# A change to a kernel

A Trainium2 kernel in raw Bass. Each change is traced through the code before it is run; then its result is given, and at the end why.

## The inputs

From the reference program:

~~~python
kernel_name = 'mk_flamingo_gated_d1_seqx_r4_173a1c'
~~~

The reference program's inputs, by name, type and shape:

~~~text
x: float32 [2, 1024, 256]
ctx_1024: float32 [2, 154, 256]
mask_BxS2_bf1: bool [2, 154]
g_xattn: float32 [1]
g_ffn: float32 [1]
L0_xattn_Wq: float32 [256, 256]
L0_xattn_bq: float32 [256]
L0_xattn_Wk: float32 [256, 256]
L0_xattn_bk: float32 [256]
L0_xattn_Wv: float32 [256, 256]
L0_xattn_bv: float32 [256]
L0_xattn_Wo: float32 [256, 256]
L0_xattn_bo: float32 [256]
L0_ffn_Wg: float32 [256, 8]
L0_ffn_W1: float32 [8, 256, 1024]
L0_ffn_b1: float32 [8, 1024]
L0_ffn_W2: float32 [8, 1024, 256]
L0_ffn_b2: float32 [8, 256]
~~~

## The kernel

This version passes the check below. Parts that the changes do not touch are left out, as marked.

~~~python
from contextlib import ExitStack
import concourse.bass as bass
import numpy as np
from concourse import mybir
P = 128
F32, F16, I32, U8 = mybir.dt.float32, mybir.dt.float16, mybir.dt.int32, mybir.dt.uint8
ALU = mybir.AluOpType
ACT = mybir.ActivationFunctionType
AX_X = mybir.AxisListType.X
N_HEADS = 16
TOP_K = 2
EPS = 1e-5
RSQRT_MAGIC = 0x5F3759DF
MASKED = -10000.0
TILES_PER_UNIT = 2
def build(nc, x, ctx, mask, g_xattn, g_ffn, wq, bq, wk, bk, wv, bv, wo, bo, wg, w1, b1, w2, b2, out):
    B, L, D = x.shape
    S = ctx.shape[1]
    E = wg.shape[1]
    F = w1.shape[2]
    N = B * L
    T = N // P
    HD = D // N_HEADS
    VC = 32
    B2_ROWS = 33
    KC = D // P
    NPAIR = N_HEADS // 2
    UT = TILES_PER_UNIT * P
    U = N // UT
# ... lines 30 to 33 left out
    NT = (N * TOP_K + E * (P - 1)) // P
    TAB = (NT + 7) // 8 * 8
# ... lines 36 to 51 left out
    with es:
        def sb(name, shape, dt=F32):
            return es.enter_context(nc.sbuf_tensor(name, shape, dt))
        def sem(name):
            return es.enter_context(nc.semaphore(name))
        X_late = sb("X_late", [P, T - 4, D])
# ... lines 58 to 64 left out
        Z, neg_half = sb("Z", [P, T, E]), sb("neg_half", [P, 6])
# ... lines 66 to 69 left out
        with ExitStack() as es_setup:
# ... lines 71 to 81 left out
            stats1 = sb("stats1", [P, T, 6])
            var1 = sb("var1", [P, T])
# ... lines 84 to 92 left out
        with ExitStack() as es_tail:
# ... lines 94 to 102 left out
            with ExitStack() as es_attn:
# ... lines 104 to 113 left out
                mv1, rstd1 = sb("mv1", [P, T, 2]), sb("rstd1", [P, T])
# ... lines 115 to 117 left out
            with ExitStack() as es_route:
                es = es_route
                ahead = sb("ahead", [P, T, E, E], F16)
                sig, gate_rows, rank = sb("sig", [P, T, E]), sb("gate_rows", [P, T, E]), sb("rank", [P, T, E])
                chosen16, chosen = sb("chosen16", [P, T * E], F16), sb("chosen", [P, TOP_K, T, E])
                sb("first_ranks_end", [P, 8192 - 2048 - 3 * 512 - 256 - 1024], U8)
                at_place, tab_rhs = sb("at_place", [P, TOP_K * T, P], F16), sb("tab_rhs", [P, TOP_K * T, TAB], F16)
                before, ones = sb("before", [P, P], F16), sb("ones", [P, P], F16)
                iota_slot, iota_tile = sb("iota_slot", [P, P], F16), sb("iota_tile", [P, TAB], F16)
                token_no, spare_row = sb("token_no", [P, TOP_K * T]), sb("spare_row", [P, 1])
# ... lines 128 to 134 stand in the diff
                expert_f = sb("expert_f", [1, TAB])
            es = outer
        xg = [sb(f"xg{i}", [P, D + E]) for i in range(3)]
        gate_sel = [sb(f"gate_sel{i}", [P, E]) for i in range(3)]
# ... lines 139 to 142 left out
        bank = [es.enter_context(nc.psum_tensor(f"bank{i}", [P, 512], F32)) for i in range(8)]
        XT_BANKS, Y_BANKS, H_BANKS = bank[4:6], bank[6:8], bank[0:4]
        K_BANKS, V_BANKS = bank[6:8], (bank[3], bank[2])
        S2_BANKS, PV_BANKS, A_BANK, Q_BANK, S1_BANKS = bank[0:2], bank[2:4], bank[4], bank[5], bank[6:8]
        x_loaded = [sem(f"x_loaded{u}") for u in range(U)]
        ctx_loaded, mask_loaded, kq_bias_loaded, bias_loaded = (sem(n) for n in ("ctx_loaded", "mask_loaded", "kq_bias_loaded", "bias_loaded"))
        wk_loaded, wq_loaded, wv_loaded, wo_loaded = (sem(f"{n}_loaded") for n in ("wk", "wq", "wv", "wo"))
        kst_zeroed, ident_zeroed, consts_made, select_made = sem("kst_zeroed"), sem("ident_zeroed"), sem("consts_made"), sem("select_made")
        mask_row_made, mask_row_landed, tanh_made = sem("mask_row_made"), sem("mask_row_landed"), sem("tanh_made")
        ctx_turned, ctxT0_made, ctxT1_made = sem("ctx_turned"), sem("ctxT0_made"), sem("ctxT1_made")
        w_turned, wT_made, b1_turned, b1_made = sem("w_turned"), sem("wT_made"), sem("b1_turned"), sem("b1_made")
        kv_filled, kv_made, mask_made = sem("kv_filled"), sem("kv_made"), sem("mask_made")
        kst_sp_landed, kst_pool_landed = sem("kst_sp_landed"), sem("kst_pool_landed")
        v_made, ctx_late_made, kst_late_made = sem("v_made"), sem("ctx_late_made"), sem("kst_late_made")
        bo_gated = sem("bo_gated")
        dve_step = sem("dve_step")
        ln1_done, x_biased = sem("ln1_done"), sem("x_biased")
        moments1_made, var1_made, rstd1_made = sem("moments1_made"), sem("var1_made"), sem("rstd1_made")
        neg_half_made, v_zeroed = sem("neg_half_made"), sem("v_zeroed")
        moments_made, var_made, rstd_made = sem("moments_made"), sem("var_made"), sem("rstd_made")
        pv_evac = sem("pv_evac")
        a_filled, a_evac, q_filled, q_high, q_free = sem("a_filled"), sem("a_evac"), sem("q_filled"), sem("q_high"), sem("q_free")
        qst_landed = [sem(f"qst_landed{i}") for i in range(3)]
        max_landed = [sem(f"max_landed{i}") for i in range(3)]
        s1_filled, rowmax_done, negmax_done = sem("s1_filled"), sem("rowmax_done"), sem("negmax_done")
        s2_filled, exp_done, pv_done = sem("s2_filled"), sem("exp_done"), sem("pv_done")
        x2_done, ln2_done = sem("x2_done"), sem("ln2_done")
        xn2_stored = sem("xn2_stored")
        consts2_made = sem("consts2_made")
# ... lines 172 to 178 stand in the diff
        gate_weighed, gate_picked = sem("gate_weighed"), sem("gate_picked")
        b2_zeroed, b2_loaded, b2_high, b2_made, x2_stored = sem("b2_zeroed"), sem("b2_loaded"), sem("b2_high"), sem("b2_made"), sem("x2_stored")
        gathered = [sem(f"gathered{i}") for i in range(3)]
        xt_filled, xh_made, xl_made = sem("xt_filled"), sem("xh_made"), sem("xl_made")
        h_filled, gelu_done, hh_made, hl_made = sem("h_filled"), sem("gelu_done"), sem("hh_made"), sem("hl_made")
        h_used, y_made, scattered = sem("h_used"), sem("y_made"), sem("scattered")
        def x_unit(u):
            return X_early[:, 2 * u:2 * u + 2, :] if u < 2 else X_late[:, 2 * u - 4:2 * u - 2, :]
        ITEMS = NPAIR + 2
        FRAMES = range(U + 2)
        def live(u):
            return 0 <= u < U
        A_USES = [("xT", 0), ("xT", 1), ("maxT", 0), ("xT", 2)]
        A_USES += [(k, u + d) for u in FRAMES for k, d in (("xn2T", -2), ("outT", -1), ("attnT", -1), ("maxT", 1), ("xT", 3)) if live(u + d) and (k, u + d) != ("outT", U - 1)]
        Q_USES = [("q", 0), ("q", 1), ("q", 2)]
# ... lines 194 to 201 stand in the diff
        KST_SP, KST_POOL = 16 * 8, 16 * 16
        def item_heads(i):
            return ("pair", i - 1 - i // 5) if i % 5 else ("late", i // 5)
        chunks = [(w1[e, k * P:(k + 1) * P, :], *(W1[:, v, e, k * F * 2:(k + 1) * F * 2].bitcast(F16) for v in range(2)))
# ... lines 206 to 210 left out
        W_SLOTS = {u: ((0, 3, 7), (0, 3, 6, 8))[u % 2] if 0 < u < U else (3, 5, 8) if u == 0 else () for u in FRAMES}
        w_steps = [(u, i) for u in FRAMES for i in W_SLOTS[u]]
        assert len(w_steps) == len(chunks) - SETUP_CHUNKS
        bias_at = {SETUP_CHUNKS - 1: 0, **{SETUP_CHUNKS + w_steps.index((u - 1, W_SLOTS[u - 1][0])): u for u in range(1, U)}}
        FIRST_NORMS = [(0,), (1, 2, 3)] + [(u,) for u in range(4, U)]
        first_norm_of = {u: n + 1 for n, units in enumerate(FIRST_NORMS) for u in units}
# ... lines 217 to 223 left out
        def send_query_high(engine, v, groups=(0, 2)):
# ... lines 225 to 234 left out
        def _(sp):
# ... lines 236 to 252 left out
            for u in range(4, U):
# ... lines 254 to 260 left out
            def send_query(v):
                sp.wait_ge(q_high, v + 1)
                if v >= 3:
                    sp.wait_ge(s2_filled, ITEMS * (v - 2))
                send_query_high(sp, v)
                sp.wait_ge(q_free, q_nth["q", v])
# ... lines 267 to 270 left out
            for u in FRAMES:
                if live(u + 1):
                    send_maxima(u + 1)
                if live(u - 1):
                    v = u - 1
                    sp.wait_ge(ln2_done, v + 1)
                    sp.dma_start(xn2_t[:, 2 * v:2 * v + 2, 0:D], xn2[:, :, :]).then_inc(xn2_stored, 16)
                    sp.dma_start(out_t[:, 2 * v:2 * v + 2, :], x_unit(v)).then_inc(x2_stored, 16)
                    if v == 0:
# ... lines 280 to 286 stand in the diff
        @block.gpsimd
        def _(pool):
            nc.gpsimd.memset(ident[:, :], 0.0).then_inc(ident_zeroed, 1)
            nc.gpsimd.memset(pad_mask[:, :], 1.0).then_inc(ident_zeroed, 1)
# ... lines 291 to 305 left out
            def first_rstd(n):
                units = FIRST_NORMS[n]
                tiles = slice(2 * units[0], 2 * units[-1] + 2)
                pool.wait_ge(moments1_made, n + 1)
                nc.gpsimd.tensor_scalar(var1[:, tiles], mv1[:, tiles, 1], EPS, None, ALU.add).then_inc(var1_made, 1)
                pool.wait_ge(var1_made, n + 1)
                nc.gpsimd.tensor_tensor(rstd1[:, tiles], var1[:, tiles], neg_half[:, 0:2 * len(units)], ALU.pow).then_inc(rstd1_made, 1)
# ... lines 313 to 320 left out
            def load(n):
                src = chunks[n][0]
                dst = W_stage[n % 2][:, :]
                if len(src.shape) == 3:
                    dst = dst.rearrange("p (c d) -> p c d", c=4)
                pool.dma_start(dst, src).then_inc(w_staged[n % 2], 16)
# ... lines 327 to 344 left out
            for n, (_, high, low) in enumerate(chunks):
                if n >= SETUP_CHUNKS:
                    u, i = w_steps[n - SETUP_CHUNKS]
                    if i == W_SLOTS[u][1] and u + 4 < U:
# ... lines 349 to 357 left out
                if n < SETUP_CHUNKS:
                    pool.wait_ge(w_high, n + 1)
                    nc.gpsimd.tensor_tensor(low, W_stage[n % 2][:, :], high, ALU.subtract).then_inc(w_setup_ready, 1)
# ... lines 361 to 366 left out
            pool.wait_ge(pv_done, ITEMS * U)
            nc.gpsimd.memset(ones[:, :], 1.0).then_inc(consts2_made, 1)
            nc.gpsimd.memset(before[:, :], 1.0).then_inc(consts2_made, 1)
            pool.wait_ge(consts2_made, 2)
            nc.gpsimd.affine_select(out=before[:, :], in_=before[:, :], compare_op=ALU.is_gt, fill=0.0, base=0,
                                    pattern=[[1, P]], channel_multiplier=-1).then_inc(consts2_made, 1)
            exact = dict(allow_small_or_imprecise_dtypes=True)
            nc.gpsimd.iota(iota_slot[:, :], pattern=[[1, P]], base=0, channel_multiplier=0, **exact).then_inc(consts2_made, 1)
            nc.gpsimd.iota(iota_tile[:, :], pattern=[[1, TAB]], base=0, channel_multiplier=0, **exact).then_inc(consts2_made, 1)
# ... lines 376 to 387 stand in the diff
                    pool.wait_ge(gate_weighed, t - 2)
                nc.gpsimd.indirect_dma_start(out=xg[t % 3][:, :], out_offset=None, in_=xn2_dram,
                                             in_offset=bass.IndirectOffsetOnAxis(ap=gather_tab[:, t:t + 1], axis=0)
                                             ).then_inc(gathered[t % 3], 16)
            def scatter(t):
                pool.wait_ge(y_made, t + 1)
                if t >= 1:
                    pool.wait_ge(scattered, 16 * t)
# ... lines 396 to 402 stand in the diff
            pool.wait_ge(scatter_made, 1)
            pool.wait_ge(x2_stored, 16 * (U + 1))
            for t in range(3, 5):
                gather(t)
# ... lines 407 to 413 left out
        def _(act):
            act.dma_start(W_nat[:, 1, :, :], wk.rearrange("(c p) d -> p c d", p=P)).then_inc(wk_loaded, 16)
            act.dma_start(mask_u8[:, :], mask.rearrange("b s -> (b s)").partition_broadcast(P)).then_inc(mask_loaded, 16)
            with nc.allow_non_contiguous_dma(reason="bias columns"):
                act.dma_start(bias_k[:, :], bk.rearrange("(c p) -> p c", p=P)).then_inc(kq_bias_loaded, 16)
                act.dma_start(bias_q[:, :], bq.rearrange("(c p) -> p c", p=P)).then_inc(kq_bias_loaded, 16)
            def weights_high(n):
# ... lines 421 to 424 left out
                ins = nc.scalar.activation(chunks[n][1], W_stage[n % 2][:, :], ACT.Copy, scale=W_SCALE)
                if n < SETUP_CHUNKS:
                    ins = nc.scalar.activation(W_stage[n % 2][:, :], W_stage[n % 2][:, :], ACT.Copy, scale=W_SCALE)
                ins.then_inc(w_high, 1)
            def evacuate_values(v, n):
                act.wait_ge(pv_done, ITEMS * v + 5 * (n + 1))
                if v >= 1:
                    act.wait_ge(q_filled, q_nth["outT", v - 1])
                nc.scalar.activation(outT[:, n, :], PV_BANKS[n][:, :], ACT.Copy).then_inc(pv_evac, 1)
            def evacuate_x(v):
                act.wait_ge(a_filled, a_nth["xT", v])
                if v >= 1:
                    act.wait_ge(q_filled, q_nth["q", v - 1])
                nc.scalar.activation(xnT[:, :, :].rearrange("p c t -> p (c t)"), A_BANK[:, :], ACT.Copy).then_inc(a_evac, 1)
            def query_high(v):
                act.wait_ge(q_filled, q_nth["q", v])
                if v >= 1:
                    act.wait_ge(qst_landed[(v - 1) % 3], QST_PER_USE * ((v - 1) // 3 + 1))
                for c in range(KC):
                    ins = nc.scalar.activation(qh[:, c, :], Q_BANK[:, c * UT:(c + 1) * UT], ACT.Identity, bias=bias_q[:, c:c + 1])
                ins.then_inc(q_high, 1)
            def evacuate_maxima(v):
                act.wait_ge(a_filled, a_nth["maxT", v])
# ... lines 448 to 453 stand in the diff
            act.dma_start(bias_o[:, :], bo.partition_broadcast(P)).then_inc(bias_loaded, 16)
            for n, dst in enumerate((WT_kv[:, 0, :, :], WT_qo[:, 0, :, :])):
                act.wait_ge(w_turned, n + 1)
                nc.scalar.activation(dst.rearrange("p c d -> p (c d)"), bank[2 + n][:, :], ACT.Copy).then_inc(wT_made, 1)
# ... lines 458 to 469 left out
            for n, dst in enumerate((WT_kv[:, 1, :, :], WT_qo[:, 1, :, :])):
                act.wait_ge(w_turned, n + 3)
                nc.scalar.activation(dst.rearrange("p c d -> p (c d)"), bank[n][:, :], ACT.Copy).then_inc(wT_made, 1)
            act.wait_ge(q_high, 1)
            send_query_high(act, 0, (0,))
            act.wait_ge(q_free, q_nth["q", 0])
# ... lines 476 to 489 left out
            nc.scalar.activation(b1T[:, :, :].bitcast(F32).rearrange("p e m -> p (e m)"), bank[0][:, 0:E * FC], ACT.Copy).then_inc(b1_made, 1)
# ... lines 491 to 498 left out
            for u in FRAMES:
                for i in range(ITEMS):
                    if live(u):
                        g = ITEMS * u + i
# ... lines 503 to 505 left out
                        nc.scalar.activation(probs[:, g % 3, :, :].rearrange("p a t -> p (a t)"), S2_BANKS[g % 2][:, :],
                                             ACT.Exp, scale=SCORE_SCALE).then_inc(exp_done, 1)
                    if u == 0 and i == 1:
                        weights_high(3)
                    if u == 0 and i == 2:
                        act.wait_ge(b2_loaded, 32)
                        nc.scalar.activation(b2x[:, :, :].bitcast(F16).rearrange("p e d -> p (e d)"), b2_stage[:, :], ACT.Copy, scale=W_SCALE).then_inc(b2_high, 1)
                    if i == 0 and live(u - 1):
                        evacuate_values(u - 1, 1)
                    if i == 0 and live(u - 2):
                        v = u - 2
                        act.wait_ge(a_filled, a_nth["xn2T", v])
                        act.wait_ge(q_filled, q_nth["wo", v])
                        nc.scalar.activation(xn2T[:, :, :, :].rearrange("p j c t -> p (j c t)"), A_BANK[:, :], ACT.Copy).then_inc(a_evac, 1)
                    if i == 1 and live(u - 2):
                        v = u - 2
                        act.wait_ge(q_filled, q_nth["logits", v])
                        nc.scalar.activation(Z[:, 2 * v:2 * v + 2, :].rearrange("p j e -> p (j e)"), Q_BANK[:, 0:2 * E],
                                             ACT.Exp, scale=-1.0).then_inc(q_free, 1)
                    if i == 4 and live(u - 1):
                        v = u - 1
                        act.wait_ge(a_filled, a_nth["attnT", v])
# ... lines 528 to 533 stand in the diff
                        evacuate_values(u, 0)
                    if i == 6 and live(u + 3):
                        evacuate_x(u + 3)
                    if i == 8 and live(u + 3):
                        query_high(u + 3)
# ... lines 539 to 548 left out
            def gelu(s):
# ... lines 550 to 558 left out
                for m in range(FC // 2):
                    ins = nc.scalar.activation(h32[s % 4][:, m * P:(m + 1) * P], H_BANKS[s % 4][:, m * P:(m + 1) * P],
                                               ACT.Gelu_apprx_tanh, scale=1.0 / W_SCALE, bias=biases[m])
# ... lines 562 to 572 left out
        def _(dve):
# ... lines 574 to 589 left out
            def normalise(dst, src, mv, rstd):
                for j in range(2):
                    ins = nc.vector.tensor_scalar(dst[:, j, :], src[:, j, :], mv[:, j, 0:1], rstd[:, j:j + 1], ALU.subtract, ALU.mult)
                return ins
            def layernorm1(v):
                if v >= 1:
                    dve.wait_ge(q_filled, q_nth["q", v - 1])
                dve.wait_ge(rstd1_made, first_norm_of[v])
                normalise(xn, x_unit(v), mv1[:, 2 * v:2 * v + 2, :], rstd1[:, 2 * v:2 * v + 2]).then_inc(ln1_done, 1)
            def weigh_values(j, src, attn=attn):
                values = src[:, :].rearrange("p (h c) -> p h c", c=VC)
                step(nc.vector.reciprocal(recip[:, j, :].unsqueeze(2), values[:, :, HD:HD + 1]))
                return nc.vector.tensor_tensor(attn[:, j, :].rearrange("p (h d) -> p h d", h=N_HEADS), values[:, :, 0:HD],
                                               recip[:, j, :].unsqueeze(2).broadcast_to([P, N_HEADS, HD]), ALU.mult)
            def first_moments(n):
# ... lines 605 to 607 left out
                tiles = slice(2 * units[0], 2 * units[-1] + 2)
                row_moments([x_unit(u) for u in units], stats1[:, tiles, :], mv1[:, tiles, :]).then_inc(moments1_made, 1)
            def query_low(v):
# ... lines 611 to 616 left out
                ins.then_inc(q_free, 1)
# ... lines 618 to 623 left out
            def negate_maxima(v):
# ... lines 625 to 627 left out
                nc.vector.tensor_scalar(negmax[:, :], rowmax[:, :], -1.0, None, ALU.mult).then_inc(negmax_done, 1)
            def rank_experts(tiles):
                n = tiles.stop - tiles.start
                step(nc.vector.tensor_scalar(Z[:, tiles, :], Z[:, tiles, :], 1.0, None, ALU.add))
                step(nc.vector.reciprocal(sig[:, tiles, :], Z[:, tiles, :]))
                for b in range(E):
                    for others, wins in ((slice(b + 1, E), ALU.is_ge), (slice(0, b), ALU.is_gt)):
                        if others.stop > others.start:
                            ins = nc.vector.tensor_tensor(ahead[:, tiles, others, b], sig[:, tiles, b:b + 1].broadcast_to([P, n, others.stop - others.start]),
                                                          sig[:, tiles, others], wins)
                step(ins)
                step(nc.vector.reduce_sum(rank[:, tiles, :].rearrange("p t e -> p (t e)"), ahead[:, tiles, :, :].rearrange("p t a b -> p (t a) b"), AX_X))
                nc.vector.tensor_scalar(chosen16[:, E * tiles.start:E * tiles.stop], rank[:, tiles, :].rearrange("p t e -> p (t e)"),
                                        float(TOP_K), None, ALU.is_lt).then_inc(chosen_made, 1)
                nc.vector.tensor_scalar(gate_rows[:, tiles, :], sig[:, tiles, :], tanh_g[:, 1:2], 1.0 / W_SCALE, ALU.mult, ALU.mult).then_inc(gates_made, 1)
                for j in range(TOP_K):
                    ins = nc.vector.tensor_scalar(chosen[:, j, tiles, :], rank[:, tiles, :], float(j), None, ALU.is_equal)
                step(ins)
            def find_places(tiles):
                n = tiles.stop - tiles.start
                at = bank[0][:, E * tiles.start:E * tiles.stop].rearrange("p (t e) -> p t e", e=E)
                for j in range(TOP_K):
                    ins = nc.vector.tensor_tensor(picked[:, j, tiles, :], chosen[:, j, tiles, :], at, ALU.mult)
                step(ins)
                step(nc.vector.reduce_sum(pos_f[:, :, tiles], picked[:, :, tiles, :], AX_X))
# ... lines 653 to 658 stand in the diff
                    ins.then_inc(places_found, 1)
                    dve.wait_ge(places_found, 1)
                else:
                    step(ins)
            def mark_tokens(j, tiles):
                for t in range(tiles.start, tiles.stop):
                    n = j * T + t
                    ins = nc.vector.tensor_scalar(at_place[:, n, :], iota_slot[:, :], place_f[:, j, t:t + 1], token_no[:, n:n + 1],
                                                  ALU.is_equal, ALU.mult)
                return ins
            def weights_low(n):
                if n == E * KC:
                    dve.wait_ge(kst_late_made, 1)
                if n == len(chunks) - 4:
                    dve.wait_ge(pv_done, ITEMS * UNITS_PER_BATCH)
                dve.wait_ge(w_high, n + 1)
                _, high, low = chunks[n]
                nc.vector.scalar_tensor_tensor(out=low, in0=W_stage[n % 2][:, :], scalar=W_SCALE, in1=high,
                                               op0=ALU.mult, op1=ALU.subtract).then_inc(w_ready, 1)
            dve.wait_ge(ctx_turned, 2)
            nc.vector.tensor_copy(ctxT[:, :, 1, 0:S], bank[1][:, 0:KC * SP].rearrange("p (c s) -> p c s", c=KC)[:, :, 0:S]).then_inc(ctxT1_made, 1)
# ... lines 680 to 684 left out
            for c in range(KC):
                dve.wait_ge(kv_filled, c + 1)
                step(nc.vector.scalar_tensor_tensor(out=kf[:, :, c, :], in0=K_BANKS[c][:, 0:B * S].rearrange("p (b s) -> p b s", b=B),
                                                    scalar=bias_k[:, c:c + 1], in1=mask_f[:, :].rearrange("p (b s) -> p b s", b=B),
                                                    op0=ALU.add, op1=ALU.mult))
# ... lines 690 to 692 left out
            row = slice(ROW_ONE, ROW_ONE + 1)
            nc.vector.tensor_scalar(mask_h[row, :], mask_f[row, :], -MASK_ADDEND, MASK_ADDEND, ALU.mult, ALU.add).then_inc(mask_row_made, 1)
# ... lines 695 to 706 left out
            step(nc.vector.tensor_scalar(bias_v_pad[:, :], bias_v[:, :], pad_mask[:, 0:1], None, ALU.mult))
# ... lines 708 to 713 left out
            for b in range(B):
                for j in range(4):
                    rows = slice(32 * j, 32 * j + 32)
                    ins = nc.vector.scalar_tensor_tensor(
# ... lines 718 to 721 left out
                        op0=ALU.mult, op1=ALU.add)
# ... lines 723 to 730 left out
            nc.vector.tensor_scalar(bias_o[:, :], bias_o[:, :], tanh_g[:, 0:1], None, ALU.mult).then_inc(bo_gated, 1)
# ... lines 732 to 734 left out
            for u in FRAMES:
                for i in range(ITEMS):
# ... lines 737 to 739 left out
                    if i == 2 and u + 4 < U:
# ... lines 741 to 743 left out
                    if i == 3 and live(u - 1):
# ... lines 745 to 747 left out
                        if v < U - 1:
                            dve.wait_ge(a_filled, a_nth["outT", v])
                            weigh_values(0, A_BANK).then_inc(a_evac, 1)
                            dve.wait_ge(q_filled, q_nth["outT", v])
                            weigh_values(1, Q_BANK).then_inc(q_free, 1)
                        for j in range(2 if v == U - 1 else 0):
# ... lines 754 to 757 left out
                    if u == 0 and i == 4:
                        last = slice(B2_ROWS - 1, B2_ROWS)
                        b2_low = b2x[last, :, :].bitcast(F16).rearrange("p e d -> p (e d)")
                        step(nc.vector.memset(b2_rows[:, :], 0.0))
                        nc.vector.memset(b2_rows[0:1, :], 1.0)
                        nc.vector.memset(b2_rows[last, :], 1.0)
                        dve.wait_ge(b2_high, 1)
                        nc.vector.scalar_tensor_tensor(out=b2_low, in0=b2_stage[last, :], scalar=W_SCALE, in1=b2_low,
                                                       op0=ALU.mult, op1=ALU.subtract).then_inc(b2_made, 1)
                    if i == 5 and live(u - 1):
                        v = u - 1
                        dve.wait_ge(q_filled, q_nth["wo", v])
                        dve.wait_ge(x_biased, v + 1)
                        unit = x_unit(v).rearrange("p j d -> p (j d)")
                        nc.vector.scalar_tensor_tensor(out=unit, in0=Q_BANK[:, :], scalar=tanh_g[:, 0:1], in1=unit,
                                                       op0=ALU.mult, op1=ALU.add).then_inc(q_free, 1)
                        dve.wait_ge(q_free, q_nth["wo", v])
# ... lines 775 to 777 left out
                        dve.wait_ge(rstd_made, v + 1)
                        dve.wait_ge(a_filled, a_nth["attnT", v])
                        normalise(xn2, x_unit(v), mv, rstd).then_inc(ln2_done, 1)
                    if i == 8 and live(u + 3):
# ... lines 782 to 807 stand in the diff
            step(nc.vector.tensor_tensor_scan(out=tile_end[:, :], data0=n_tiles[:, :], data1=no_add[:, :], initial=0.0, op0=ALU.add, op1=ALU.add))
            step(nc.vector.tensor_tensor(tile_base[:, :], tile_end[:, :], n_tiles[:, :], ALU.subtract))
            find_places(LATE)
            step(nc.vector.tensor_tensor(picked[:, :, :, :].rearrange("p k t e -> p (k t) e"), chosen[:, :, :, :].rearrange("p k t e -> p (k t) e"),
                                         tile_base[:, :].unsqueeze(1).broadcast_to([P, TOP_K * T, E]), ALU.mult))
            step(nc.vector.reduce_sum(base_f[:, :, :].rearrange("p k t -> p (k t)"), picked[:, :, :, :].rearrange("p k t e -> p (k t) e"), AX_X))
            step(nc.vector.tensor_tensor(tile_f[:, :, :], local_f[:, :, :], base_f[:, :, :], ALU.add))
            for j in range(TOP_K):
                nc.vector.tensor_tensor(tab_rhs[:, j * T:(j + 1) * T, :], tile_f[:, j, :].unsqueeze(2).broadcast_to([P, T, TAB]),
                                        iota_tile[:, :].unsqueeze(1).broadcast_to([P, T, TAB]), ALU.is_equal).then_inc(rhs_made, 1)
            for j in range(TOP_K):
                ins = mark_tokens(j, LATE)
            ins.then_inc(late_marked, 1)
# ... lines 821 to 828 left out
            nc.vector.tensor_scalar(empty[:, :], TAB_BANK[:, 0:TAB], 0.0, None, ALU.is_equal)
            step(nc.vector.tensor_scalar(token_m1[:, :], TAB_BANK[:, 0:TAB], -1.0, None, ALU.add))
            nc.vector.scalar_tensor_tensor(out=scatter_tab[:, :], in0=empty[:, :], scalar=spare_row[:, 0:1], in1=token_m1[:, :],
                                           op0=ALU.mult, op1=ALU.add).then_inc(scatter_made, 1)
            def to_low(t):
# ... lines 834 to 837 left out
                nc.vector.tensor_tensor(gate_sel[t % 3][:, :], xg[t % 3][:, D:D + E], expert_hot[:, t, :], ALU.mult).then_inc(gate_weighed, 1)
# ... lines 839 to 847 left out
            def weigh_y(t):
# ... lines 849 to 852 left out
                nc.vector.tensor_scalar(y_sb[t % 3][:, :], Y_BANKS[t % 2][:, 0:D], gate_tab[:, t:t + 1], None, ALU.mult).then_inc(y_made, 1)
# ... lines 854 to 865 left out
        def _(pe):
            pe.wait_ge(consts_made, 1)
            pe.wait_ge(ctx_loaded, 32)
            for b in range(B):
                for c in range(KC):
                    nc.tensor.transpose(bank[b][:, c * SP:c * SP + P], ctx_a[:, b, c * P:(c + 1) * P], ident[:, :])
                    ins = nc.tensor.transpose(bank[b][:, c * SP + P:c * SP + S], ctx_b[:, b, c * P:(c + 1) * P], ident[0:S2, 0:S2])
                ins.then_inc(ctx_turned, 1)
            def turn_weights(which, dst):
                for c in range(KC):
                    for o in range(KC):
                        ins = nc.tensor.transpose(dst[:, c * D + o * P:c * D + (o + 1) * P], W_nat[:, which, o, c * P:(c + 1) * P], ident[:, :])
                ins.then_inc(w_turned, 1)
            pe.wait_ge(wk_loaded, 16)
            turn_weights(1, bank[2])
            pe.wait_ge(wq_loaded, 16)
            turn_weights(0, bank[3])
# ... lines 883 to 894 left out
            def q_use(kind, v):
                n = q_nth[kind, v]
                if n >= 2:
                    pe.wait_ge(q_free, n - 1)
            def softmax_v(g):
                u, i = divmod(g, ITEMS)
                kind, n = item_heads(i)
                b = u // UNITS_PER_BATCH
                pe.wait_ge(exp_done, g + 1)
# ... lines 904 to 907 left out
                for a in range(2):
                    rhs = probs[:, g % 3, a, :]
                    if kind == "pair":
                        q, j = divmod(2 * n + a, 4)
                        dst, lhs = PV_BANKS[q // 2][VC * j:VC * (j + 1), q % 2 * UT:(q % 2 + 1) * UT], v_a[b][:, 2 * n + a, :]
                    else:
                        dst, lhs = PV_BANKS[n][:, a * UT:(a + 1) * UT], v_b[b][:, 2 * n + a, :, :].rearrange("p j c -> p (j c)")
                    ins = nc.tensor.matmul(dst, lhs, rhs, start=(i % 5 == 0 and a == 0), stop=(i % 5 == 4), skip_group_check=True)
# ... lines 916 to 931 left out
            def turn_values(j, dst):
                for q in range(4):
                    ins = nc.tensor.transpose(dst[:, q * P:(q + 1) * P], outT[:, q // 2, q % 2 * UT + j * P:q % 2 * UT + (j + 1) * P], ident[:, :])
# ... lines 935 to 946 left out
                    for k in range(KC):
                        ins = nc.tensor.matmul(Q_BANK[:, c * UT:(c + 1) * UT], WT_qo[:, 0, k, c * P:(c + 1) * P], xnT[:, k, :], start=(k == 0), stop=(k == KC - 1))
                ins.then_inc(q_filled, 1)
            def turn_maxima(v):
# ... lines 951 to 956 stand in the diff
            pe.wait_ge(wv_loaded, 16)
            turn_weights(2, bank[0])
            pe.wait_ge(wo_loaded, 16)
            turn_weights(3, bank[1])
# ... lines 961 to 974 left out
            nc.tensor.transpose(bank[0][:, 0:E * FC], b1_nat[:, :], ident[0:E * FC, 0:E * FC]).then_inc(b1_turned, 1)
# ... lines 976 to 982 left out
            for u in FRAMES:
                for i in range(ITEMS):
                    if i == 0 and live(u - 1):
                        softmax_v(ITEMS * u - 1)
                    if live(u):
                        g = ITEMS * u + i
                        b = u // UNITS_PER_BATCH
                        kind, n = item_heads(i)
                        if g >= 2:
                            pe.wait_ge(exp_done, g - 1)
# ... lines 993 to 998 left out
                        dst = S2_BANKS[g % 2]
                        if kind == "pair":
                            for a in range(2):
                                ins = nc.tensor.matmul(dst[:, a * UT:(a + 1) * UT], kst[0:ROWS, b, n, a, 0:P], qst[u % 3][0:ROWS, n, :],
                                                       start=True, stop=True)
                        else:
                            for p in range(4 * n, 4 * n + 4):
                                half, q = p % 2, (p // 2) % 2
                                ins = nc.tensor.matmul(dst[64 * half:64 * half + 64, q * UT:(q + 1) * UT], kst_late[b][0:ROWS, p, :],
# ... lines 1008 to 1012 left out
                    if i >= 1 and live(u):
                        softmax_v(ITEMS * u + i - 1)
                    for v, n in maxima[1:2]:
                        max_scores(v, n)
                    if u == U and i == 0:
                        pe.wait_ge(rowmax_done, 2 * NPAIR * U)
                        pe.wait_ge(pv_evac, 2 * U)
                        for j in range(2):
                            turn_values(j, LAST_TURN[j]).then_inc(last_turned, 1)
                    if i == 0 and live(u - 2):
                        v = u - 2
                        a_use("xn2T", v)
                        pe.wait_ge(ln2_done, v + 1)
                        for j in range(2):
# ... lines 1027 to 1032 stand in the diff
                        pe.wait_ge(a_evac, a_nth["xn2T", v])
                        for j in range(2):
                            for c in range(KC):
                                ins = nc.tensor.matmul(Q_BANK[:, j * E:(j + 1) * E], xn2T[:, j, c, :], wg_sb[:, c, :], start=(c == 0), stop=(c == KC - 1))
                        ins.then_inc(q_filled, 1)
                    if i == 2 and u < U and live(u - 1):
# ... lines 1039 to 1044 left out
                    if i == 4 and live(u - 1):
                        v = u - 1
                        a_use("attnT", v)
                        if v < U - 1:
                            pe.wait_ge(q_free, q_nth["outT", v])
                        else:
                            pe.wait_ge(last_weighed, 2)
                        rows = attn if v < U - 1 else xn
# ... lines 1053 to 1063 left out
                        ins.then_inc(q_filled, 1)
                    if i == 5 and live(u + 1):
                        turn_maxima(u + 1)
                    if i == 6 and live(u + 3):
                        turn_x(u + 3)
# ... lines 1069 to 1097 stand in the diff
            def turn(t):
                pe.wait_ge(gathered[t % 3], 16 * (t // 3 + 1))
                if t >= 2:
                    pe.wait_ge(xl_made, t - 1)
                for c in range(KC):
# ... lines 1103 to 1122 left out
            def layer1(t, m, weights):
                s = 2 * t + m // (FC // 2)
                dst = H_BANKS[s % 4][:, m % 4 * P:(m % 4 + 1) * P]
# ... lines 1126 to 1129 left out
                for c in range(KC):
                    cut = slice(c * P, (c + 1) * P)
                    wh, wl = weights[2 * c:2 * c + 2]
                    nc.tensor.matmul(dst, wh, xh[t % 3][:, cut], start=(c == 0), stop=False)
                    nc.tensor.matmul(dst, wh, xl[t % 3][:, cut], start=False, stop=False)
                    ins = nc.tensor.matmul(dst, wl, xh[t % 3][:, cut], start=False, stop=(c == KC - 1))
                if m % (FC // 2) == FC // 2 - 1:
                    ins.then_inc(h_filled, 1)
            def layer2(t, m, both, row):
# ... lines 1139 to 1143 left out
                cut = slice(m % 4 * P, (m % 4 + 1) * P)
# ... lines 1145 to 1210 left out
~~~

## The check

Each version is built for the chip and then run in the instruction-level simulator with its race detector on. The run must end, and the outputs must be finite and agree with the reference within bounds. A version can fail by a data race, a semaphore race, a deadlock, NaN or inf, wrong values, a read of memory that it has not written, or a refusal by the build. The simulator fills memory that was never written with NaN and refuses most reads of bytes that still belong to an earlier tile.

## Change 1, to the kernel above

~~~diff
--- before.py
+++ after.py
@@ -128,7 +128,9 @@
                 picked = sb("picked", [P, TOP_K, T, E])
                 n_int, n_tiles, tile_end, tile_base, no_add = (sb("n_int", [P, E], I32), sb("n_tiles", [P, E]), sb("tile_end", [P, E]),
                                                                 sb("tile_base", [P, E]), sb("no_add", [P, E]))
-                pos_f, local_f, place_f, base_f, tile_f = (sb(n, [P, TOP_K, T]) for n in ("pos_f", "local_f", "place_f", "base_f", "tile_f"))
+                pos_f, local_f, place_f, base_f, tile_f, place_neg = (sb(n, [P, TOP_K, T]) for n in (
+                    "pos_f", "local_f", "place_f", "base_f", "tile_f", "place_neg"))
+                token_neg = sb("token_neg", [P, TOP_K * T])
                 pos_i, local_i, place_i = (sb(n, [P, TOP_K, T], I32) for n in ("pos_i", "local_i", "place_i"))
                 empty, token_m1 = sb("empty", [P, TAB]), sb("token_m1", [P, TAB])
                 past, begun = sb("past", [P, TAB, E], F16), sb("begun", [P, TAB, E], F16)
@@ -172,7 +174,8 @@
         w_staged, w_used, w_ready = [sem("w_staged0"), sem("w_staged1")], sem("w_used"), sem("w_ready")
         w_high, w_setup_ready = sem("w_high"), sem("w_setup_ready")
         chosen_made, ranked, rhs_made, tab_filled = sem("chosen_made"), sem("ranked"), sem("rhs_made"), sem("tab_filled")
-        places_found, first_marked, second_marked, late_marked = (sem(n) for n in ("places_found", "first_marked", "second_marked", "late_marked"))
+        places_found, squares_made, first_marked, second_marked, late_marked = (sem(n) for n in (
+            "places_found", "squares_made", "first_marked", "second_marked", "late_marked"))
         last_turned, last_weighed = sem("last_turned"), sem("last_weighed")
         gates_made, gates_stored, gather_made, scatter_made, experts_made = (sem(n) for n in (
             "gates_made", "gates_stored", "gather_made", "scatter_made", "experts_made"))
@@ -194,8 +197,8 @@
         Q_USES += [(k, u + d) for u in FRAMES for k, d in (("logits", -2), ("outT", -1), ("wo", -1), ("q", 3)) if live(u + d) and (k, u + d) != ("outT", U - 1)]
         a_nth = {use: n + 1 for n, use in enumerate(A_USES)}
         q_nth = {use: n + 1 for n, use in enumerate(Q_USES)}
-        FIRST, NEXT, LATE = slice(0, T - 2 * TILES_PER_UNIT), slice(T - 2 * TILES_PER_UNIT, T - TILES_PER_UNIT), slice(T - TILES_PER_UNIT, T)
-        EARLY = slice(0, NEXT.stop)
+        FIRST, SECOND, NEXT, LATE = (slice(a, b) for a, b in ((0, T - 6), (T - 6, T - 4), (T - 4, T - 2), (T - 2, T)))
+        EARLY = slice(0, SECOND.stop)
         LAST_TURN = bank[6:8]
         TAB_BANK = bank[6]
         QST_PER_USE, MAX_PER_USE = 12 * 16, 2 * 16
@@ -280,7 +283,7 @@
                         sp.dma_start(out[N:N + P, :], X_early[:, 0, :]).then_inc(x2_stored, 16)
                 if live(u + 3):
                     send_query(u + 3)
-            for n, tiles in enumerate((FIRST, NEXT, LATE)):
+            for n, tiles in enumerate((FIRST, SECOND, NEXT, LATE)):
                 sp.wait_ge(gates_made, n + 1)
                 sp.dma_start(xn2_t[:, tiles, D:D + E], gate_rows[:, tiles, :]).then_inc(gates_stored, 16)
             sp.wait_ge(x2_stored, 16 * (U + 1))
@@ -376,12 +379,6 @@
             nc.gpsimd.iota(token_no[:, :], pattern=[[0, TOP_K], [P, T]], base=1, channel_multiplier=1, **exact).then_inc(consts2_made, 1)
             nc.gpsimd.iota(spare_row[:, :], pattern=[[0, 1]], base=N + 1, channel_multiplier=1, **exact).then_inc(consts2_made, 1)
             second_rstd(U - 1)
-            pool.wait_ge(consts2_made, 7)
-            pool.wait_ge(places_found, 1)
-            for t in range(EARLY.start, EARLY.stop):
-                n = T + t
-                ins = nc.gpsimd.tensor_scalar(at_place[:, n, :], iota_slot[:, :], place_f[:, 1, t:t + 1], token_no[:, n:n + 1], ALU.is_equal, ALU.mult)
-            ins.then_inc(second_marked, 1)
             def gather(t):
                 if t >= 3:
                     pool.wait_ge(xt_filled, t - 2)
@@ -396,7 +393,7 @@
                 nc.gpsimd.indirect_dma_start(out=out, out_offset=bass.IndirectOffsetOnAxis(ap=scatter_tab[:, t:t + 1], axis=0),
                                              in_=y_sb[t % 3][:, :], in_offset=None, compute_op=ALU.add).then_inc(scattered, 16)
             pool.wait_ge(xn2_stored, 16 * U)
-            pool.wait_ge(gates_stored, 16 * 3)
+            pool.wait_ge(gates_stored, 16 * 4)
             pool.wait_ge(gather_made, 1)
             for t in range(3):
                 gather(t)
@@ -448,6 +445,11 @@
                 if v >= 1:
                     act.wait_ge(max_landed[(v - 1) % 3], MAX_PER_USE * ((v - 1) // 3 + 1))
                 nc.scalar.activation(negmaxT[:, :], A_BANK[0:2 * N_HEADS, 0:P], ACT.Copy).then_inc(a_evac, 1)
+            def clip_rows(tiles):
+                for t in tiles:
+                    n = T + t
+                    ins = nc.scalar.activation(at_place[:, n, :], at_place[:, n, :], ACT.Relu, scale=token_neg[:, n:n + 1], bias=token_no[:, n:n + 1])
+                return ins
             act.wait_ge(ctx_turned, 1)
             nc.scalar.activation(ctxT[:, :, 0, 0:S], bank[0][:, 0:KC * SP].rearrange("p (c s) -> p c s", c=KC)[:, :, 0:S], ACT.Copy).then_inc(ctxT0_made, 1)
             act.dma_start(bias_v[:, :], bv.partition_broadcast(P)).then_inc(bias_loaded, 16)
@@ -528,6 +530,15 @@
                         if v >= 1:
                             act.wait_ge(q_filled, q_nth["logits", v - 1])
                         nc.scalar.activation(attnT[:, :, :, :].rearrange("p j c t -> p (j c t)"), A_BANK[:, :], ACT.Copy).then_inc(a_evac, 1)
+                    if u == U and i == 5:
+                        act.wait_ge(places_found, 1)
+                        for t in range(EARLY.start, EARLY.stop):
+                            ins = nc.scalar.activation(at_place[:, T + t, :], iota_slot[:, :], ACT.Square, bias=place_neg[:, 1, t:t + 1])
+                        ins.then_inc(squares_made, 1)
+                        act.wait_ge(squares_made, 1)
+                        clip_rows(range(EARLY.start, EARLY.stop // 2))
+                    if u == U + 1 and i == 2:
+                        clip_rows(range(EARLY.stop // 2, EARLY.stop)).then_inc(second_marked, 1)
                     if i == 5 and live(u + 1):
                         evacuate_maxima(u + 1)
                     if i == 6 and live(u):
@@ -653,6 +664,8 @@
                 step(nc.vector.tensor_copy(pos_i[:, :, tiles], pos_f[:, :, tiles]))
                 nc.vector.tensor_scalar(place_i[:, :, tiles], pos_i[:, :, tiles], P - 1, None, ALU.bitwise_and)
                 step(nc.vector.tensor_scalar(local_i[:, :, tiles], pos_i[:, :, tiles], 7, None, ALU.logical_shift_right))
+                if tiles is EARLY:
+                    nc.vector.tensor_scalar(place_neg[:, 1, tiles], place_i[:, 1, tiles], -1.0, None, ALU.mult)
                 nc.vector.tensor_copy(place_f[:, :, tiles], place_i[:, :, tiles])
                 ins = nc.vector.tensor_copy(local_f[:, :, tiles], local_i[:, :, tiles])
                 if tiles is EARLY:
@@ -782,26 +795,36 @@
                         query_low(u + 3)
                     if i >= 1 and i - 1 in W_SLOTS[u]:
                         weights_low(SETUP_CHUNKS + w_steps.index((u, i - 1)))
-                    if u == U - 1 and i == 8:
+                    if u == U - 2 and i == 9:
                         dve.wait_ge(s2_filled, ITEMS * (U - 2))
                         dve.wait_ge(qst_landed[(U - 1) % 3], QST_PER_USE * ((U - 1) // 3 + 1))
                         step(nc.vector.memset(ahead[:, :, :, :], 0.0))
                         nc.vector.memset(chosen16[:, :], 0.0)
+                        dve.wait_ge(q_free, q_nth["logits", U - 4])
+                        rank_experts(FIRST)
+                    if u == U - 1 and i == 4:
                         dve.wait_ge(q_free, q_nth["logits", U - 3])
-                        rank_experts(FIRST)
+                        rank_experts(SECOND)
                     if u == U and i == 4:
                         dve.wait_ge(pv_done, ITEMS * U)
                         nc.vector.memset(no_add[:, :], 0.0)
+                        dve.wait_ge(consts2_made, 7)
+                        nc.vector.tensor_scalar(token_neg[:, :], token_no[:, :], -1.0, None, ALU.mult)
                         dve.wait_ge(q_free, q_nth["logits", U - 2])
                         rank_experts(NEXT)
-                    if u == U and i == 8:
-                        dve.wait_ge(consts2_made, 7)
                         dve.wait_ge(ranked, 1)
                         find_places(EARLY)
-                        mark_tokens(0, EARLY).then_inc(first_marked, 1)
+                        mark_tokens(0, slice(0, EARLY.stop // 2))
+                    if u == U and i == 6:
+                        mark_tokens(0, slice(EARLY.stop // 2, EARLY.stop))
+                    if u == U and i == 8:
+                        dve.wait_ge(ranked, 2)
+                        find_places(NEXT)
+                        mark_tokens(0, NEXT)
+                        mark_tokens(1, NEXT).then_inc(first_marked, 1)
             dve.wait_ge(q_free, len(Q_USES))
             rank_experts(LATE)
-            dve.wait_ge(ranked, 2)
+            dve.wait_ge(ranked, 3)
             step(nc.vector.tensor_scalar(n_int[:, :], bank[1][:, 0:E], float(P - 1), None, ALU.add))
             step(nc.vector.tensor_scalar(n_int[:, :], n_int[:, :], 7, None, ALU.logical_shift_right))
             step(nc.vector.tensor_copy(n_tiles[:, :], n_int[:, :]))
@@ -951,6 +974,20 @@
                 a_use("maxT", v)
                 pe.wait_ge(negmax_done, v + 1)
                 nc.tensor.transpose(A_BANK[0:2 * N_HEADS, 0:P], negmax[:, :], ident[:, :]).then_inc(a_filled, 1)
+            def count_places(tiles, first=False, last=False):
+                a, b = tiles.start, tiles.stop
+                if first:
+                    nc.tensor.matmul(bank[0][:, 0:T * E], before[:, :], chosen16[:, :], start=True, stop=False, skip_group_check=True)
+                else:
+                    nc.tensor.matmul(bank[0][:, a * E:b * E], before[:, :], chosen16[:, a * E:b * E], start=False, stop=last and b - a == 1, skip_group_check=True)
+                for j in range(1, T - a):
+                    seen = min(T - j, b)
+                    nc.tensor.matmul(bank[0][:, (a + j) * E:(seen + j) * E], ones[:, :], chosen16[:, a * E:seen * E], start=False, stop=last and j == T - a - 1,
+                                     skip_group_check=True)
+                for t in range(a, b):
+                    ins = nc.tensor.matmul(bank[1][:, 0:E], ones[:, :], chosen16[:, t * E:(t + 1) * E], start=(first and t == a), stop=(last and t == b - 1),
+                                           skip_group_check=True)
+                ins.then_inc(ranked, 1)
             turn_x(0)
             pe.wait_ge(wT_made, 2)
             query(0)
@@ -1027,6 +1064,11 @@
                             for c in range(KC):
                                 ins = nc.tensor.transpose(A_BANK[:, (j * KC + c) * P:(j * KC + c + 1) * P], xn2[:, j, c * P:(c + 1) * P], ident[:, :])
                         ins.then_inc(a_filled, 1)
+                    if u == U and i == 0:
+                        pe.wait_ge(consts2_made, 3)
+                        pe.wait_ge(exp_done, ITEMS * U)
+                        pe.wait_ge(chosen_made, 2)
+                        count_places(EARLY, first=True)
                     if i == 1 and live(u - 2):
                         v = u - 2
                         q_use("logits", v)
@@ -1069,29 +1111,18 @@
                     if i == 7 and live(u + 3):
                         query(u + 3)
                     if u == U and i == 6:
-                        pe.wait_ge(consts2_made, 3)
-                        pe.wait_ge(chosen_made, 2)
-                        nc.tensor.matmul(bank[0][:, 0:T * E], before[:, :], chosen16[:, :], start=True, stop=False, skip_group_check=True)
-                        for j in range(1, T):
-                            seen = min(T - j, EARLY.stop)
-                            nc.tensor.matmul(bank[0][:, j * E:(j + seen) * E], ones[:, :], chosen16[:, 0:seen * E], start=False, stop=False, skip_group_check=True)
-                        for t in range(EARLY.stop):
-                            ins = nc.tensor.matmul(bank[1][:, 0:E], ones[:, :], chosen16[:, t * E:(t + 1) * E], start=(t == 0), stop=False, skip_group_check=True)
-                        ins.then_inc(ranked, 1)
-            pe.wait_ge(chosen_made, 3)
-            late = chosen16[:, E * LATE.start:E * T]
-            nc.tensor.matmul(bank[0][:, E * LATE.start:E * T], before[:, :], late, start=False, stop=False, skip_group_check=True)
-            nc.tensor.matmul(bank[0][:, E * (LATE.start + 1):E * T], ones[:, :], late[:, 0:E], start=False, stop=True, skip_group_check=True)
-            for t in range(LATE.start, T):
-                ins = nc.tensor.matmul(bank[1][:, 0:E], ones[:, :], chosen16[:, t * E:(t + 1) * E], start=False, stop=(t == T - 1), skip_group_check=True)
-            ins.then_inc(ranked, 1)
-            order = [j * T + t for tiles in (EARLY, LATE) for j in range(TOP_K) for t in range(tiles.start, tiles.stop)]
+                        pe.wait_ge(chosen_made, 3)
+                        count_places(NEXT)
+            pe.wait_ge(chosen_made, 4)
+            count_places(LATE, last=True)
+            order = [t for t in range(NEXT.stop)] + [T + t for t in range(NEXT.start, NEXT.stop)] + [T + t for t in range(EARLY.stop)]
+            order += [j * T + t for j in range(TOP_K) for t in range(LATE.start, LATE.stop)]
             pe.wait_ge(first_marked, 1)
             for m, n in enumerate(order):
                 pe.wait_ge(rhs_made, n // T + 1)
-                if m == EARLY.stop:
+                if n == T:
                     pe.wait_ge(second_marked, 1)
-                if m == TOP_K * EARLY.stop:
+                if n == LATE.start:
                     pe.wait_ge(late_marked, 1)
                 ins = nc.tensor.matmul(TAB_BANK[:, 0:TAB], at_place[:, n, :], tab_rhs[:, n, :], start=(m == 0), stop=(m == len(order) - 1))
             ins.then_inc(tab_filled, 1)
~~~

### Trace

1. Hunks in order.
 - Buffers: `place_neg` [P,2,T] and `token_neg` [P,2T], F32, added among the routing buffers.
 - Semaphore `squares_made` added.
 - Slices: FIRST/SECOND/NEXT/LATE, with EARLY ending at `SECOND.stop`.
 - SP: four gate stores.
 - Pool: the marking loop for `second_marked` is removed; `gates_stored` is waited at 16*4.
 - ACT: `clip_rows`; Square and Relu writes into `at_place` at (U,5) and (U+1,2).
 - DVE: `place_neg` made in `find_places`; ranking moved to (U-2,9), (U-1,4) and (U,4); places and marks at (U,4), (U,6), (U,8).
 - PE: `count_places` on bank[0] and bank[1] at (U,0), (U,6) and after the loop; a new `order`.

2. Numbers. The pad `8192 - 2048 - 3*512 - 256 - 1024` matches T=16, E=8: `ahead` is 2048 bytes, three buffers of 512, `chosen16` 256, `chosen` 1024. So U=8, FIRST=0..9, SECOND=10..11, NEXT=12..13, LATE=14..15, EARLY=0..11. The two added buffers take 256 bytes per partition.

3. Are the logits there for each ranking? Logits of unit v are filled at frame v+2, i=1, and ACT writes Z and increments `q_free`. FIRST (units 0 to 4) waits `logits, U-4` = unit 4, frame 6 i=1, and runs at frame 6 i=9. SECOND waits unit 5 (frame 7 i=1) and runs at (7,4). NEXT waits unit 6 at (8,4). LATE waits all of `Q_USES`. Each matches its tiles.

4. Does the earlier memset of `ahead` trample live attention data? It keeps `s2_filled, ITEMS * (U - 2)` and the `qst_landed` wait for unit 7. These do not name a frame, so moving the code to (6,9) keeps that protection. The owners of the bytes are in left-out lines. Deadlock: unit 5's scores are issued in frame 5 and unit 7's query is sent by SP in frame 4, so both waits are met.

5. Counts. `chosen_made` runs 1 to 4: PE waits 2, 3, 4. `ranked` runs 1 to 3: DVE waits 1, 2, 3. `gates_made` gives four stores, and Pool waits 64. These agree.

6. `count_places` arithmetic. EARLY: the `before` matmul covers all 128 columns with start=True, and j=1..15 uses seen=min(16-j,12). NEXT, a=12: `before` on columns 96:112; j=1 adds tiles 12,13 to 13,14; j=2 to 14,15; j=3 has seen=13 and adds tile 12 to 15. LATE: `before` on 14,15; j=1 adds tile 14 to 15. Only the very first matmul per bank has start=True, so later ones find the bits set and accumulate. The prefix counts are right.

7. Does the EARLY matmul, which reads all of `chosen16`, race with DVE writing tiles 12,13 in `rank_experts(NEXT)`? DVE first waits `q_free, q_nth["logits", U - 2]`. ACT increments that after `q_filled` from the logits matmuls at (8,1), which PE issues after (8,0). The Trainium skill's TensorE page says matmuls complete in program order, so the read is over. Ordered.

8. Are banks 0 and 1 free at (8,0)? `exp_done, ITEMS * U` covers the last softmax reads. `before` and `ones` come from Pool after `pv_done` 80, whose last increment PE makes in `softmax_v(ITEMS * u - 1)` just above at (8,0). No cycle there on the printed lines.

9. ACT marking. Square(iota - place) is 0 on the match and at least 1 elsewhere, at most 16129, which F16 holds. Relu(token - token*sq) gives token or 0; token is at most 2048, exact in F16. ACT waits `places_found`, and DVE had waited `consts2_made, 7`, so `iota_slot`, `token_no`, `token_neg` and `place_neg` are written. `place_neg` reads `place_i` after the stepped shift. The in-place Relu waits `squares_made`. `clip_rows` covers 0..5 then 6..11, and `second_marked` sits on the last. PE waits it at n==T, which follows T+12 and T+13, covered by `first_marked`. The values hold.

10. Deadlock at (8,5) on ACT: `places_found` needs DVE (8,4), which needs `ranked` 1 from PE (8,0), ACT's (8,1) and Pool's iotas, placed before `second_rstd(U-1)`. None needs ACT past i=5. No cycle.

11. PSUM bank[0] between PE and DVE. DVE at (8,4) runs `rank_experts(NEXT)`, which increments `chosen_made` to 3 midway. It then does `gate_rows`, two `chosen` compares and a step, waits `ranked, 1`, and in `find_places(EARLY)` reads `at = bank[0][:, 0:96]` twice. PE at (8,6) waits only `chosen_made, 3` and then writes bank[0][:, 96:112] and on to column 127. Does anything make PE wait for DVE's reads? `ranked` flows from PE to DVE. `places_found` is waited by ACT and DVE alone in the printed lines.

12. Other PE waits between (8,0) and (8,6): `last_weighed, 2` comes from DVE at (8,3), before the reads. The attnT evacuation is ACT at (8,4), before ACT's `places_found` wait. The `wo` use waits `q_free` up to the logits of unit 6. `turn_maxima`, `turn_x` and `query` are not live at u=8. Lines 1053 to 1063 are left out, but they belong to the unchanged `attnT` and `wo` stages. Nothing printed closes it.

13. Do the sides meet in time? PE sits at `chosen_made` 3 while DVE does the long ranking. On release it issues four small matmuls to bank[0], while DVE has about three short ops before reading the same bank. Bytes are disjoint (columns 0:96 against 96:128), but bank and quadrants are the same. The Trainium skill's PSUM page says such a pair collides even at different addresses and must be guarded by bank. In the old code the late count waited for an increment that DVE made after `find_places(EARLY)` in its own order; moving NEXT out of EARLY removed that.

14. The LATE count waits `chosen_made` 4, which DVE issues after `find_places(NEXT)`, so it is guarded. Only the NEXT count is exposed.

15. Weighing: arithmetic, counts and waits otherwise close. The one open place is PE's `count_places(NEXT)` against DVE's `find_places(EARLY)` on bank[0], unordered on every schedule. The forecast is a PSUM bank conflict reported as a data race; the remaining doubt is whether disjoint columns are judged by bank.

Verdict before the run: it fails with a data race (chance of passing: 22 in 100).

### Result

The version failed with a data race.

~~~text
PsumBankConflict: PSUM bank conflict (core 0): DVE READ(bank0) and the earlier PE WRITE(bank0) both use PSUM bank 0, partitions 0-31, and nothing orders them: the earlier instruction is PE instruction #805 and engine DVE is only synchronized with PE instructions through #793.
Prior Instruction I-5875 :  PE Matmult out=[dt.float32@bank0_set+120:[[512, 128], [1, 8]]] in=[dt.float16@chosen16_set+96:[[128, 128], [1, 8]], dt.float16@ones_set:[[128, 128], [1, 128]]] start_tensor_calc=False stop_tensor_calc=False tile_size=(128, 128) tile_position=(0, 0) 
Current Instruction I-3698 : DVE TensorTensor wait:S[ranked]>=1 out=[dt.float32@picked_set:[[256, 128], [1, 96]]] in=[dt.float32@chosen_set:[[256, 128], [1, 96]], dt.float32@bank0_set:[[512, 128], [1, 96]]] op=AluOpType.mult 
~~~

## Trying a fix

Steps 11 to 13 found this fault. PE instruction #805 writes `bank0_set+120`, the tile 15 columns of `count_places(NEXT)`; DVE's read of 96 columns, waiting only for `ranked` 1, is in `find_places(EARLY)`. PE must wait for `places_found` 1, which follows that read.

~~~diff
--- before.py
+++ after.py
@@ -1113,4 +1113,5 @@
                     if u == U and i == 6:
                         pe.wait_ge(chosen_made, 3)
+                        pe.wait_ge(places_found, 1)
                         count_places(NEXT)
             pe.wait_ge(chosen_made, 4)
~~~

DVE increments `places_found` after both stepped reads of bank 0, so the NEXT matmuls follow them. DVE needs only `ranked` 1 from PE at (8,0) to get there, so no cycle shows. The LATE count is already held by `chosen_made` 4. The remaining risk is a fault hidden behind this one: `at_place` is now written at (8,4) and (8,5), over bytes whose earlier owners are in left-out lines. Chance of passing: 77 in 100.

The patched version passed the check.

The pass confirms that the added wait on `places_found` closes the bank conflict and brings no deadlock; the patched version was not run on a chip. It cures the fault. It gives up the overlap of the NEXT count with `find_places(EARLY)`, including its conversions. The forecast's "DVE needs only `ranked` 1 from PE" is false: at (8,4) DVE also waits `pv_done, ITEMS * U` and, through ACT, unit 6's logits. PE issues what both need at (8,0) and (8,1), ahead of its new wait at (8,6), so no cycle follows. Its "both stepped reads" is loose too: `step(ins)` takes only the second read, and the first stands before it in DVE's order.

## Why change 1 failed

The deciding rule is a skill page's: the Trainium skill's PSUM page says accesses by two engines to one bank and quadrant at the same time collide even at different addresses, with wrong reads and status 1004. On a chip DVE's reads could therefore be wrong when the two overlap; not run.

In the kernel before the change, the later count waited for `rank_experts(LATE)`, which DVE issues after `find_places(EARLY)`.

The trace in hindsight. The forecast was right, by the true cause. Step 11 decided it by asking what makes PE wait for DVE's reads; step 13 supplied the bank rule and the protection lost with the old EARLY. Recounted: four bank[0] matmuls for NEXT, three DVE ops between the increment and the reads, and columns 96 to 127 against 0 to 95 all hold. Step 12 rested on left-out lines for `last_weighed` and the `wo` stage, and step 4 on unseen buffer owners. The failing run settles step 12's gap for this pair, and step 15's doubt: disjoint columns are judged by bank. It leaves step 4 unsettled by itself, but the patched version keeps that code and passed. Step 9's "which F16 holds" is right only for the range: F16 rounds 16129 to 16128, which changes no result, because the Relu gives 0 for any square of at least 1. No second fault was named.

To carry over. When a PSUM accumulation is split so that PE resumes while another engine reads earlier columns, check that something PE waits for comes after those reads, judging the pair by bank and quadrant and not by column.
